# A change to a kernel

A Trainium2 kernel in raw Bass. Each change is traced through the code before it is run; then its result is given, and at the end why.

## The inputs

The reference program's inputs, by name, type and shape:

~~~text
x: float32 [12500, 128]
src: int32 [200000]
dst: int32 [200000]
edge_attr_4: float32 [200000, 4]
edge_attr_64: float32 [200000, 64]
edge_weight: float32 [200000]
node_vec1: float32 [12500, 1]
L0_gnn_W_self: float32 [128, 128]
L0_gnn_b_self: float32 [128]
L0_gnn_W_neigh: float32 [128, 128]
L0_gnn_b_neigh: float32 [128]
L0_gnn_scale: float32 [256]
L0_gnn_offset: float32 [256]
L1_gnn_W_sc0: float32 [32, 32]
L1_gnn_W_sc1: float32 [32, 32]
L1_gnn_W_l1_0: float32 [32, 32]
L1_gnn_W_l1_1: float32 [32, 32]
L1_gnn_W_fc1: float32 [64, 64]
L1_gnn_W_fc2: float32 [64, 128]
L1_gnn_W_l2_A0: float32 [32, 32]
L1_gnn_W_l2_B0: float32 [32, 32]
L1_gnn_W_l2_C1: float32 [32, 32]
L1_gnn_W_l2_D1: float32 [32, 32]
L1_gnn_W_l3_A: float32 [32, 1]
L1_gnn_W_l3_B: float32 [32, 1]
~~~

## The kernel

This version passes the check below. Parts that the changes do not touch are left out, as marked.

~~~python
import concourse.bass as bass
from concourse import mybir
from contextlib import ExitStack
F32 = mybir.dt.float32
I32 = mybir.dt.int32
ALU = mybir.AluOpType
ACT = mybir.ActivationFunctionType
AX = mybir.AxisListType
P = 128
N = 12500
E = 200000
D = 128
MUL = 32
# ... lines 14 to 16 left out
TS = 2 * TH
SG = 2 * HE
NSG = -(-E // SG)
# ... lines 20 to 22 left out
NH = 2 * NSG
IDLE = TWICE // HE * TH
W = 40
NT = max(N + W + 4, -(-N // 512) * 512)
FAR = 1.0e6
NP = P
CB = 4
# ... lines 30 to 41 left out
UN = 4
TR = 8
HC = 2
HB = NP * HC
NHB = -(-N // HB)
HLAST = (N - (NHB - 1) * HB) // HC
def sweep(eng, body, first, last, lo, hi, ring=UN):
# ... lines 49 to 55 left out
def at(s, q, j, back, ring=UN):
    return s - back, q + (j - back) // ring, (j - back) % ring
def settle(eng, mark):
    eng.sem_inc(mark, 1)
def done(eng, signal, step, back=0):
    if not isinstance(step, int) or step >= back:
        eng.wait_ge(signal, step - back + 1)
def uses(eng, signal, rnd, each):
    if not isinstance(rnd, int) or rnd > 0:
        eng.wait_ge(signal, rnd * each)
def refine(dve, v, r0, t, r, steps, m):
    dve.scalar_tensor_tensor(out=t[:, 0, :], in0=r0, scalar=-0.5, in1=v, op0=ALU.mult, op1=ALU.mult).then_inc(steps, 1)
    dve.wait_ge(steps, m * 3 + 1)
    dve.tensor_tensor(t[:, 1, :], t[:, 0, :], r0, ALU.mult).then_inc(steps, 1)
    dve.wait_ge(steps, m * 3 + 2)
    dve.scalar_tensor_tensor(out=r, in0=t[:, 1, :], scalar=1.5, in1=r0, op0=ALU.add, op1=ALU.mult).then_inc(steps, 1)
    dve.wait_ge(steps, m * 3 + 3)
def graph_layers(nc, a, out):
    with ExitStack() as ctx:
        def sb(name, shape, dt=F32):
            return ctx.enter_context(nc.sbuf_tensor(name, shape, dt))
        def sem(name):
            return ctx.enter_context(nc.semaphore(name))
        def bank(name, shape, scope):
            return scope.enter_context(nc.psum_tensor(name, shape, F32))
# ... lines 81 to 89 left out
        base = sb("base", [P, NH])
        base_i = sb("base_i", [1, NH], I32)
        lower = sb("lower", [P, P])
        spare = sb("spare", [P, 1])
        npass_i = sb("npass_i", [1, 1], I32)
        nsum_i = sb("nsum_i", [1, 1], I32)
        iota_f = sb("iota_f", [P, P])
        ident = sb("ident", [P, P])
        ones = sb("ones", [P, P])
        self_wT = sb("self_wT", [P, D])
        neigh_wT = sb("neigh_wT", [P, D])
# ... lines 101 to 107 stand in the diff
        attr_s = sb("attr_s", [NP, NB * CB])
        attr_h = sb("attr_h", [NP, NHB * HC])
        ZPART = NPAD * D // P // ZSPLIT
        assert ZPART * ZSPLIT * P == NPAD * D
        early = ctx.enter_context(ExitStack())
        offs = early.enter_context(nc.sbuf_tensor("offs_s", [P, D], F32))
        zeros = early.enter_context(nc.sbuf_tensor("zeros", [P, ZPART], F32))
        dst0 = early.enter_context(nc.sbuf_tensor("dst0", [P, NH, TH], F32))
# ... lines 116 to 123 stand in the diff
        e64_p = early.enter_context(nc.sbuf_tensor("e64_first", [P, NPRE, TS, EF], F32))
        first_ld = [sem(f"first_groups_ld{i}") for i in range(NPRE)]
        with ExitStack() as s0:
            def tmp(name, shape, dt=F32):
                return s0.enter_context(nc.sbuf_tensor(name, shape, dt))
# ... lines 129 to 148 left out
            ps_w = bank("ps_w", [P, 2, D], s0)
# ... lines 150 to 163 left out
            with nc.Block() as block:
                @block.sync
                def _(sp):
# ... lines 167 to 171 left out
                    for g in range(NPRE):
# ... lines 173 to 175 left out
                        sp.dma_start(srow_p[:, g, :],
                                     a["src"][of_g].rearrange("(o e) -> o e", o=1).to_broadcast([P, SG])).then_inc(first_ld[g], 16)
# ... lines 178 to 193 left out
                    sp.dma_start(attr_r[NB - 1:NB, 0:PLAST, :].rearrange("b p c -> b (p c)"),
                                 a["node_vec1"][(NB - 1) * BN:N].rearrange("(b n) o -> b (n o)", b=1)).then_inc(wts_in, 16)
                    sp.dma_start(attr_rh[0:NHB - 1, :, :].rearrange("b p c -> b (p c)"),
                                 a["node_vec1"][0:(NHB - 1) * HB].rearrange("(b n) o -> b (n o)", b=NHB - 1)).then_inc(wts_in, 16)
                    sp.dma_start(attr_rh[NHB - 1:NHB, 0:HLAST, :].rearrange("b p c -> b (p c)"),
                                 a["node_vec1"][(NHB - 1) * HB:N].rearrange("(b n) o -> b (n o)", b=1)).then_inc(wts_in, 16)
# ... lines 200 to 209 left out
                def _(pool):
# ... lines 211 to 217 left out
                    pool.memset(ident[:, :], 0.0).then_inc(idn, 1)
# ... lines 219 to 225 left out
                def _(dve):
                    step = 0
                    def link(ins):
                        nonlocal step
                        step += 1
                        ins.then_inc(step0, 1)
                        dve.wait_ge(step0, step)
# ... lines 233 to 247 left out
                    dve.tensor_tensor(diag[:, :, :], ident[0:98, None, 0:98].to_broadcast([98, 4, 98]),
                                      ext[:, 0, :, None].to_broadcast([98, 4, 98]), ALU.mult).then_inc(diag_d, 1)
                    dve.tensor_reduce(span1[:, :], span[:, :], AX.X, ALU.max).then_inc(span_d, 1)
# ... lines 251 to 293 left out
                def _(pe):
# ... lines 295 to 304 left out
                    pe.transpose(ps_s[:, :], span1[:, :], ident[0:98, 0:98]).then_inc(span_t, 1)
# ... lines 306 to 328 left out
        def live_sg(s):
            return not isinstance(s, int) or 0 <= s < NSG
        def live_self(b):
            return not isinstance(b, int) or 0 <= b < NHB
        assert NHB * UN == NSG
        with ExitStack() as s2:
            def tmp(name, shape, dt=F32):
                return s2.enter_context(nc.sbuf_tensor(name, shape, dt))
            def sem(name):
                return s2.enter_context(nc.semaphore(name))
# ... lines 339 to 344 left out
            hot = tmp("hot0", [P, 2, TS, W])
# ... lines 346 to 385 left out
            w_in, w_scaled = sem("late_w_in"), sem("late_w_scaled")
            s_keep = sem("self_keep")
            s_tr, s_xT, s_mm, s_relu = sem("self_tr"), sem("self_xT"), sem("self_mm"), sem("self_relu")
            s_stat, s_var, s_cen, s_hn, s_add, s_sd = (sem("self_stat"), sem("self_var"), sem("self_cen"), sem("self_hn"),
                                                       sem("self_add"), sem("self_sd"))
            s_rs, s_nw, s_res = sem("self_rs"), sem("self_nw"), sem("self_res")
# ... lines 392 to 397 stand in the diff
                return q if j < NPRE else q + 1
            assert IDLE % NTAB == 0 and IDLE % 2 == 0
            npass = nc.values_load(npass_i[0:1, 0:1], min_val=1, max_val=N // W + 1)
            with nc.Fori(0, npass):
                with nc.Block() as block:
                    @block.sync
                    def _(sp):
                        def loads(s, q, j):
                            b0 = sp.value_load(near_i[0:1, bass.ds(s * 2, 1)], min_val=0, max_val=N - W)
                            b1 = sp.value_load(near_i[0:1, bass.ds(s * 2 + 1, 1)], min_val=0, max_val=N - W)
# ... lines 408 to 412 left out
                            if not is_first(s):
                                sp.dma_start(src_s[:, j, :].rearrange("p (h k) -> p h k", h=2),
                                             edges_of(a["src"], e0, False)).then_inc(ld[j], 16)
                                sp.dma_start(srow_s[:, j, :],
                                             a["src"][bass.ds(e0, SG)].rearrange("(o e) -> o e", o=1).to_broadcast([P, SG])).then_inc(ld[j], 16)
                                sp.dma_start(ew_s[:, j, :].rearrange("p (h k) -> p h k", h=2),
                                             edges_of(a["edge_weight"], e0, False)).then_inc(ld[j], 16)
                            sp.dma_start(xw_s[:, j, 0, :], a["x"][bass.ds(b0, W), :]).then_inc(xw_ld[j], 16)
                            sp.dma_start(xw_s[:, j, 1, :], a["x"][bass.ds(b1, W), :]).then_inc(xw_ld[j], 16)
# ... lines 422 to 425 left out
                        def self_rows(t, n, b):
                            return t[bass.ds(b * HB, n * HC), :].rearrange("(p c) d -> p (c d)", c=HC)
                        def self_used(b):
                            return HLAST if isinstance(b, int) and b == NHB - 1 else NP
                        def late_weights():
                            n = 0
                            def put(to, fro):
                                nonlocal n
                                sp.dma_start(to, fro).then_inc(w_in, 16)
                                n += 16
                            for r in range(2):
                                put(fc2_w[EF * r:EF * (r + 1), D * r:D * (r + 1)], a["L1_gnn_W_fc2"])
# ... lines 438 to 453 stand in the diff
                            if live_sg(s):
                                loads(s, q, j)
                                if j == 2:
                                    done(sp, s_xT, q, 1)
# ... lines 458 to 460 left out
                            if j == 3 and live_self(q - 2):
# ... lines 462 to 470 left out
                        for i in range(UN):
                            sp.wait_ge(hid_st[i], 16 * len(range(i, NSG, UN)))
                        sp.wait_ge(res_st, 16 * NHB)
                    @block.vector
                    def _(dve):
                        def self_statistics(b):
# ... lines 477 to 486 left out
                            dve.tensor_scalar(var[:, :], mv[:, :, 1], 1e-9, None, ALU.add).then_inc(s_var, 1)
                        def self_result(b):
# ... lines 489 to 492 left out
                            for c in range(HC):
                                last = dve.tensor_scalar(hn[:, c, :], h[:, c, :], mv[:, c, 0:1], rs[:, c:c + 1],
                                                         ALU.subtract, ALU.mult)
                            last.then_inc(s_cen, 1)
                            done(dve, s_cen, b)
                            dve.tensor_tensor(hn[:, :, :], hn[:, :, :], vecs[0:NP, 0, None, :].to_broadcast([NP, HC, D]),
                                              ALU.mult).then_inc(s_hn, 1)
                            done(dve, s_hn, b)
                            done(dve, s_keep, b)
                            dve.tensor_tensor(hn[:, :, :], hn[:, :, :], x_keep[:, :, :], ALU.add).then_inc(s_add, 1)
                            done(dve, s_add, b)
                            uses(dve, res_st, b, 16)
# ... lines 505 to 525 stand in the diff
                                edge_part(s, q, j)
                            if isinstance(s, int) and s == NSG - 1:
                                late_weights()
                            if j == 1 and live_self(q - 1):
                                self_statistics(q - 1)
                            if j == 2 and live_self(q - 1):
                                self_result(q - 1)
                        def edge_part(s, q, j):
# ... lines 534 to 567 left out
                            dve.tensor_scalar(away[:, 0, :], srcf[:, :], -1.0, spare[:, 0:1], ALU.mult, ALU.add).then_inc(n_away, 1)
                            done(dve, n_before, s)
                            done(dve, n_away, s)
                            dve.scalar_tensor_tensor(out=away[:, 1, :], in0=before[:, :], scalar=1.0, in1=away[:, 0, :],
                                                     op0=ALU.min, op1=ALU.mult).then_inc(n_away2, 1)
                            done(dve, n_away2, s)
                            done(dve, n_scat, s, 3)
                            dve.tensor_tensor(to_i[:, j, :], away[:, 1, :], srcf[:, :], ALU.add).then_inc(n_to, 1)
                            done(dve, e_sig, s)
                            uses(dve, hid_st[j], q, 16)
                            dve.scalar_tensor_tensor(out=hid[:, j, :, :], in0=sig[:, k, :, :], scalar=1.679,
                                                     in1=ps_h[k][:, :, :], op0=ALU.mult, op1=ALU.mult).then_inc(e_hid, 1)
                        sweep(dve, body, 0, NSG + 3, 4, 192)
                        dve.tensor_scalar(base[:, :], base[:, :], float(W), None, ALU.add).then_inc(n_bases, 1)
# ... lines 582 to 584 left out
                        dve.tensor_scalar(near0[:, :], base[:, :], float(N - W), None, ALU.min).then_inc(n_bases, 1)
                        dve.wait_ge(n_bases, 3)
                        dve.scalar_tensor_tensor(out=dst0[:, :, :], in0=past[:, :, :], scalar=FAR, in1=dst0[:, :, :],
                                                 op0=ALU.mult, op1=ALU.add).then_inc(n_bases, 1)
# ... lines 589 to 642 left out
                    def _(act):
                        def body(s, q, j):
                            m, r, i = at(s, q, j, 1)
                            if live_sg(m):
# ... lines 647 to 650 left out
                                act.copy(vals[:, i, TH:TS, :], ps_v[1][:, :, :]).then_inc(n_vals, 1)
                            if live_sg(s):
# ... lines 653 to 655 left out
                                act.copy(eT[:, k, :, :], ps_t[:, :, :]).then_inc(e_eT, 1)
# ... lines 657 to 659 left out
                                act.copy(near[:, k, TH:TS, :], ps_n[1][:, :, :]).then_inc(n_near, 1)
# ... lines 661 to 663 left out
                            if j == 3 and live_self(q):
                                uses(act, x_ld, q + 1, 16)
                                done(act, s_add, q, 1)
                                act.copy(x_keep[:, :, :], x_in[:, :, :]).then_inc(s_keep, 1)
                                done(act, s_tr, q)
                                done(act, s_mm, q, 1)
                                act.copy(xT[:, :, :], ps_self[:, 0, :, 0:NP]).then_inc(s_xT, 1)
# ... lines 671 to 680 left out
                    def _(pool):
                        def adds_so_far(i, s, t):
                            return (s - 1) * PER + t // NTAB + len(range(i, TS, HEAD) if i < HEAD else ())
                        def body(s, q, j):
# ... lines 685 to 687 left out
                            for t in range(IDLE if isinstance(s, int) and s == NSG - 1 else 0, TS):
# ... lines 689 to 697 left out
                                pool.indirect_dma_start(
                                    out=sums_d[i], out_offset=bass.IndirectOffsetOnAxis(ap=to_i[:, j, t:t + 1], axis=0),
                                    in_=vals[:, j, t, :], in_offset=None, compute_op=ALU.add).then_inc(added[i], 16)
                        sweep(pool, body, 0, NSG, 4, 192)
                        for i in range(NTAB):
                            pool.wait_ge(added[i], 16 * (adds_so_far(i, NSG, 0) - IDLE // NTAB))
                        pool.dma_reset(range(min(x.num for x in added), max(x.num for x in added) + 1))
                nums = sorted(x.num for x in sems0)
# ... lines 706 to 713 stand in the diff
        e4_ld = [sem(f"e_e4_ld{i}") for i in range(UN)]
        hid_ld = [sem(f"e_hid_ld{i}") for i in range(UN)]
# ... lines 716 to 726 stand in the diff
            def tmp(name, shape, dt=F32):
                return s3.enter_context(nc.sbuf_tensor(name, shape, dt))
            b_in = tmp("b_in", [NP, UN, CB, D])
            t_in = tmp("t_in", [NP, TR, CB, D])
# ... lines 731 to 763 left out
            with nc.Block() as block:
# ... lines 765 to 777 left out
                def _(pool):
                    pool.memset(blank[:, :], 0.0).then_inc(m_blank, 1)
                    def body(b, q, j):
                        for t in range(1, NTAB):
                            m, r, i = at(b, q, j, 2 * t - 1, TR)
                            if live(m):
# ... lines 784 to 788 left out
                                pool.dma_start(flat(t_in[0:used(m), i, :, :]), rows_of(sums_d[t], m),
                                               accum_op=ALU.add).then_inc(t_acc[i], 16)
                        m, r, i = at(b, q, j, 10, TR)
                        r, i = quad(r, i)
                        if live(m):
                            done(pool, m_cen, m)
                            done(pool, m_x1, m, 2)
                            pool.tensor_tensor(y[:, i % 2, :, :], h[:, i % 2, :, :],
                                               vecs[0:NP, 1, None, :].to_broadcast([NP, CB, D]), ALU.mult).then_inc(m_hs, 1)
                            done(pool, m_hs, m)
                            uses(pool, b_ld[i], r + 1, 16)
                            pool.tensor_tensor(y[:, i % 2, :, :], y[:, i % 2, :, :], b_in[:, i, :, :], ALU.add).then_inc(m_y, 1)
# ... lines 801 to 838 left out
                def _(act):
# ... lines 840 to 846 left out
                    def body(b, q, j):
                        if live(b):
                            act.copy(clear[:, bass.ds(b * (2 * NT // NB), 2 * NT // NB)], blank[:, :]).then_inc(cleared, 1)
                            done(act, m_sum, b)
                            done(act, m_mm, b, 2)
                            act.copy(nT[:, j % 2, :, :], ps_n[:, :, 0:NP]).then_inc(m_nT, 1)
# ... lines 853 to 860 left out
                        if live(m):
                            done(act, m_tr, m)
                            done(act, m_f, m, 2)
                            act.copy(x1T[:, i % 2, :, :], ps_t[:, :, 0:NP]).then_inc(m_x1T, 1)
# ... lines 865 to 870 left out
                        if live(m):
                            done(act, m_f, m)
                            uses(act, pk_st[i], r, 32)
                            for c in range(CB):
                                act.activation(pack[:, i, c, 1, :], ps_f[i % 2][:, c, 0:D], ACT.Copy,
                                               scale=attr_s[:, bass.ds(m * CB + c, 1)])
                                last = act.activation(f_sb[:, i, c, :], ps_f[i % 2][:, c, D:2 * D], ACT.Copy,
                                                      scale=attr_s[:, bass.ds(m * CB + c, 1)])
# ... lines 879 to 883 left out
                def _(dve):
                    def statistics(m, rows, which, eps):
# ... lines 886 to 895 left out
                        dve.tensor_scalar(var[:, which, :], mv[:, which, :, 1], eps, None, ALU.add).then_inc(m_var[which], 1)
# ... lines 897 to 921 left out
        with ExitStack() as s4:
            def tmp(name, shape, dt=F32):
                return s4.enter_context(nc.sbuf_tensor(name, shape, dt))
            src_s = tmp("src_e", [P, UN, TS], I32)
            e4_s = tmp("e4_s", [P, UN, TS, 4])
            hid = tmp("hid_e", [P, UN, TS // 2, P])
# ... lines 928 to 946 stand in the diff
            o_sb = tmp("o_sb", [NP, HC, D])
            th = tmp("th", [NP, HC])
            k2 = tmp("k2", [NP, HC])
            over = tmp("over", [NP, HC])
# ... lines 951 to 969 left out
            with nc.Block() as block:
                @block.vector
                def _(dve):
                    dve.tensor_copy(base[:, :], base0[:, :])
                    dve.tensor_copy(base_i[:, :], base0[0:1, :]).then_inc(clear_d, 1)
                    dve.wait_ge(clear_d, 1)
                    dve.wait_ge(cleared, NB)
            npass = nc.values_load(nsum_i[0:1, 0:1], min_val=1, max_val=N // W + 2)
            with nc.Fori(0, npass):
                with nc.Block() as block:
                    @block.sync
                    def _(sp):
                        def body(s, q, j):
                            e0 = first_edge(sp, s)
                            uses(sp, gath[j], q, 16 * TS)
                            settle(sp, passed)
                            done(sp, e_hot, s, UN)
                            done(sp, e_fc2, s, UN)
                            sp.dma_start(src_s[:, j, :].rearrange("p (h k) -> p h k", h=2),
                                         edges_of(a["src"], e0, False)).then_inc(src_ld[j], 16)
                            sp.dma_start(hid[:, j, :, :].rearrange("p t e -> p (t e)"), hid_d[bass.ds(s * P, P), :]).then_inc(hid_ld[j], 16)
                            sp.dma_start(e4_s[:, j, :, :].rearrange("p (h k) e -> p h (k e)", h=2),
                                         edges_of(a["edge_attr_4"], e0, True)).then_inc(e4_ld[j], 16)
                        sweep(sp, body, 0, NSG, 4, 192)
                    @block.gpsimd
                    def _(pool):
                        def body(s, q, j):
                            uses(pool, src_ld[j], q + 1, 16)
                            done(pool, e_prod, s, UN)
                            settle(pool, passed)
                            for t in range(idle_tiles(s), TS):
                                pool.indirect_dma_start(
                                    out=fg[:, j, t, :], out_offset=None, in_=f_d,
                                    in_offset=bass.IndirectOffsetOnAxis(ap=src_s[:, j, t:t + 1], axis=0)).then_inc(gath[j], 16)
                        sweep(pool, body, 0, NSG, 4, 192)
                        for i in range(UN):
                            pool.wait_ge(gath[i], 16 * (TS * len(range(i, NSG, UN)) - (IDLE if i == (NSG - 1) % UN else 0)))
                        pool.dma_reset(range(min(x.num for x in gath), max(x.num for x in gath) + 1))
                    @block.tensor
                    def _(pe):
                        def body(s, q, j):
                            if live_sg(s):
                                k = j % 2
                                uses(pe, hid_ld[j], q + 1, 16)
                                done(pe, e_prod, s, 2)
                                for t in range(TS // 2):
                                    last = pe.matmul(ps_w[k][:, 2 * t:2 * t + 2, :, :], hid[:, j, t, :], fc2_w[:, :],
                                                     start=True, stop=True)
                                last.then_inc(e_fc2, 1)
# ... lines 1019 to 1054 stand in the diff
                        def body(s, q, j):
                            if live_sg(s):
                                k = j % 2
                                uses(act, e4_ld[j], q + 1, 16)
# ... lines 1059 to 1075 stand in the diff
                                uses(act, g_out, hb, 16)
                                for c in range(HC):
                                    last = act.activation(o_sb[:, c, :], y[:, c, :], ACT.Identity,
                                                          bias=nb[:, c:c + 1], scale=rs[:, c:c + 1])
                                last.then_inc(g_o, 1)
                            if j == 0 and live_self(q - 3):
                                done(act, g_arg, q - 3)
                                done(act, g_t, q - 3, 1)
                                act.activation(trig[:, :, :], r1[:, :, :], ACT.Sin).then_inc(g_trig, 1)
                            if j == 1 and live_self(q - 4):
                                hb = q - 4
                                done(act, g_o, hb)
                                act.dma_start(half_rows(out, hb, half_used(hb)),
                                              o_sb[0:half_used(hb), :, :].rearrange("p c d -> p (c d)")).then_inc(g_out, 16)
                            if j == 2 and live_self(q - 2):
                                done(act, g_t, q - 2, 1)
                                act.dma_start(xs_in[:, :, :, :].rearrange("p c g d -> p (c g d)"),
                                              half_rows(xs_d, q - 2, NP)).then_inc(g_xs, 16)
                            if j == 2 and live_self(q - 3):
                                done(act, g_var, q - 3)
                                done(act, g_rs, q - 3, 1)
                                act.activation(sd[:, :], var[:, :], ACT.Sqrt).then_inc(g_sd, 1)
                        sweep(act, body, 0, END, FIRST, 192)
# ... lines 1099 to 1117 stand in the diff
                            for n, part in enumerate(TWO_PI):
                                link(4 + n, dve.scalar_tensor_tensor(out=th[:, :], in0=k2[:, :], scalar=-part, in1=th[:, :],
                                                                     op0=ALU.mult, op1=ALU.add))
                            link(7, dve.tensor_scalar(r1[:, 0, :], th[:, :], PI, -PI, ALU.min, ALU.max))
                            link(8, dve.tensor_scalar(th[:, :], th[:, :], 1.5707963267948966, None, ALU.add))
                            link(9, dve.tensor_scalar(over[:, :], th[:, :], PI, -6.283185307179586, ALU.is_gt, ALU.mult))
                            link(10, dve.tensor_tensor(th[:, :], th[:, :], over[:, :], ALU.add))
                            link(11, dve.tensor_scalar(r1[:, 1, :], th[:, :], PI, -PI, ALU.min, ALU.max))
                            settle(dve, g_arg)
                        def combined(hb):
                            done(dve, g_trig, hb)
                            dve.tensor_tensor(sin_a[:, :], trig[:, 0, :], attr_h[:, bass.ds(hb * HC, HC)], ALU.mult).then_inc(g_sin, 1)
                            dve.wait_ge(g_sin, hb * 2 + 1)
                            dve.tensor_scalar(sin_a[:, :], sin_a[:, :], 1.0 / 32.0, None, ALU.mult).then_inc(g_sin, 1)
                            uses(dve, g_xs, hb + 1, 16)
                            for c in range(HC):
                                last = dve.scalar_tensor_tensor(out=t_sb[:, c, :], in0=xs_in[:, c, 1, :],
                                                                scalar=trig[:, 1, c:c + 1], in1=xs_in[:, c, 0, :],
                                                                op0=ALU.mult, op1=ALU.add)
                            last.then_inc(g_t, 1)
                            done(dve, g_t, hb)
                            dve.wait_ge(g_sin, hb * 2 + 2)
# ... lines 1140 to 1146 stand in the diff
                            done(dve, g_y, hb)
                            for c in range(HC):
                                last = dve.bn_stats(st6[:, c, :], y[:, c, :])
                            last.then_inc(g_st, 1)
                            dve.wait_ge(g_st, hb * 2 + 1)
# ... lines 1152 to 1155 left out
                            dve.wait_ge(g_st, hb * 2 + 2)
                            done(dve, g_sd, hb, 1)
                            dve.tensor_scalar(var[:, :], mv[:, :, 1], 1e-5, None, ALU.add).then_inc(g_var, 1)
                        def normalised(hb):
                            done(dve, g_sd, hb)
                            dve.reciprocal(r0[:, :], sd[:, :]).then_inc(g_rs, 1)
                            done(dve, g_rs, hb)
                            refine(dve, var[:, :], r0[:, :], nw, rs[:, :], g_nw, hb)
                            dve.scalar_tensor_tensor(out=nb[:, :], in0=mv[:, :, 0], scalar=-1.0,
                                                     in1=rs[:, :], op0=ALU.mult, op1=ALU.mult).then_inc(g_nb, 1)
                        def body(s, q, j):
                            if live_sg(s):
                                k = j % 2
                                done(dve, e_raw, s, 1)
                                dve.tensor_tensor(rel[:, :, :], dstf[:, bass.ds(s * 2, 2), :],
                                                  base[:, bass.ds(s * 2, 2), None].to_broadcast([P, 2, TH]),
# ... lines 1172 to 1207 stand in the diff
                                dve.tensor_copy(staged[:, :, :], table[:, :, bass.ds((q - 2) * HB, HB)]).then_inc(g_stage, 1)
                            if j == 3 and live_self(q - 2):
                                angle(q - 2)
                            if j == 1 and live_self(q - 3):
                                combined(q - 3)
                            if j == 3 and live_self(q - 3):
                                normalised(q - 3)
                        sweep(dve, body, 0, END, FIRST, 192)
                        dve.tensor_scalar(base[:, :], base[:, :], float(W), None, ALU.add).then_inc(e_bases, 1)
                        dve.wait_ge(e_bases, 1)
                        dve.tensor_scalar(base_i[:, :], base[0:1, :], float(N), None, ALU.min).then_inc(e_bases, 1)
                        dve.wait_ge(e_bases, 2)
# ... lines 1220 to 1239 left out
~~~

## The check

Each version is built for the chip and then run in the instruction-level simulator with its race detector on. The run must end, and the outputs must be finite and agree with the reference within bounds. A version can fail by a data race, a semaphore race, a deadlock, NaN or inf, wrong values, a read of memory that it has not written, or a refusal by the build. The simulator fills memory that was never written with NaN and refuses most reads of bytes that still belong to an earlier tile.

## Change 1, to the kernel above

~~~diff
--- before.py
+++ after.py
@@ -101,7 +101,7 @@
         node_w = sb("node_w", [P, 2 * D])
         fc1_w = sb("fc1_w", [P, 2 * EF])
         fc2_w = sb("fc2_w", [P, 2 * D])
-        lin_w = sb("lin_w", [P, 5, D])
+        lin_w = sb("lin_w", [P, 2, D + 1])
         bias4 = sb("bias4", [1, 2, CB, D])
         vecs = sb("vecs", [P, 4, D])
         attr = sb("attr", [NP, NB * CB])
@@ -116,8 +116,7 @@
         near0 = early.enter_context(nc.sbuf_tensor("near0", [P, NH], F32))
         near_i = early.enter_context(nc.sbuf_tensor("near_i", [1, NH], I32))
         sc_f = early.enter_context(nc.sbuf_tensor("sc_f", [P, D], F32))
-        lin_f = early.enter_context(nc.sbuf_tensor("lin_f", [P, 4, D], F32))
-        ang_f = early.enter_context(nc.sbuf_tensor("ang_f", [P, 1], F32))
+        lin_f = early.enter_context(nc.sbuf_tensor("lin_f", [P, 2, D + 1], F32))
         src_p = early.enter_context(nc.sbuf_tensor("src_first", [P, NPRE, TS], I32))
         srow_p = early.enter_context(nc.sbuf_tensor("srow_first", [P, NPRE, SG], I32))
         ew_p = early.enter_context(nc.sbuf_tensor("ew_first", [P, NPRE, TS], F32))
@@ -392,6 +391,7 @@
             sems0 = [w_in, w_scaled, x_ld, res_st, s_tr, s_xT, s_mm, s_relu, s_stat, s_var, s_keep, s_cen, s_hn, s_add, s_sd, s_rs, s_nw, s_res] + ld + xw_ld + added + e64_ld + hid_st + [e_tr, e_eT, e_fc1, e_sig, e_hid] + [n_srcf, n_rel, n_hot, n_same, n_before, n_away, n_away2, n_to, n_psn, n_near,
                                           n_psv, n_vals, n_scat, n_bases]
             PER = TS // NTAB
+            LATE = 20
             def is_first(s):
                 return isinstance(s, int) and s < NPRE
             def loads_so_far(q, j):
@@ -438,16 +438,16 @@
                             put(node_w[0:MUL, D:D + MUL], a["L1_gnn_W_l1_0"])
                             put(sc_f[0:MUL, 0:MUL], a["L1_gnn_W_sc0"])
                             put(lin_f[0:MUL, 0, 0:MUL], a["L1_gnn_W_l2_A0"])
-                            put(ang_f[0:MUL, 0:1], a["L1_gnn_W_l3_A"])
+                            put(lin_f[0:MUL, 0, D:D + 1], a["L1_gnn_W_l3_A"])
+                            put(lin_f[3 * MUL:D, 1, 0:MUL], a["L1_gnn_W_l2_B0"])
+                            put(lin_f[3 * MUL:D, 1, D:D + 1], a["L1_gnn_W_l3_B"])
                             for d in range(3):
                                 c = MUL * (d + 1)
                                 put(node_w[MUL + d:D:3, D + c:D + c + MUL], a["L1_gnn_W_l1_1"])
                                 put(sc_f[MUL + d:D:3, c:c + MUL], a["L1_gnn_W_sc1"])
                                 put(lin_f[c:c + MUL, 0, c:c + MUL], a["L1_gnn_W_l2_D1"])
-                                put(lin_f[0:MUL, d + 1, c:c + MUL], a["L1_gnn_W_l2_C1"])
-                                put(lin_f[c:c + MUL, d + 1, 0:MUL], a["L1_gnn_W_l2_B0"])
-                                put(ang_f[c:c + MUL, 0:1], a["L1_gnn_W_l3_B"])
-                            assert n == 16 * 24
+                                put(lin_f[c - MUL:c, 1, c:c + MUL], a["L1_gnn_W_l2_C1"])
+                            assert n == 16 * LATE
                         def body(s, q, j):
                             if isinstance(s, int) and s == NSG - UN:
                                 late_weights()
@@ -505,21 +505,16 @@
                             dve.tensor_tensor(res[:, :, :], hn[:, :, :], offs[:, None, :].to_broadcast([NP, HC, D]),
                                               ALU.add).then_inc(s_res, 1)
                         def late_weights():
-                            dve.wait_ge(w_in, 16 * 24)
-                            for d in range(3):
-                                c = MUL * (d + 1)
-                                dve.tensor_scalar(lin_f[c:c + MUL, d + 1, 0:MUL], lin_f[c:c + MUL, d + 1, 0:MUL],
-                                                  3.0 ** -0.5, None, ALU.mult)
-                                dve.tensor_scalar(ang_f[c:c + MUL, 0:1], ang_f[c:c + MUL, 0:1],
-                                                  3.0 ** -0.5, None, ALU.mult)
+                            dve.wait_ge(w_in, 16 * LATE)
+                            dve.tensor_scalar(lin_f[3 * MUL:D, 1, :], lin_f[3 * MUL:D, 1, :], 3.0 ** -0.5, None, ALU.mult)
                             dve.tensor_scalar(fc2_w[:, :], fc2_w[:, :], 1.0 / 8.0, None, ALU.mult).then_inc(w_scaled, 1)
                             dve.wait_ge(w_scaled, 1)
                             dve.tensor_copy(node_w[:, 0:MUL], sc_f[:, 0:MUL])
                             dve.tensor_copy(node_w[:, MUL:D].rearrange("p (w d) -> p d w", d=3),
                                             sc_f[:, MUL:D].rearrange("p (d w) -> p d w", d=3))
-                            dve.tensor_copy(lin_w[:, 4, :], ang_f[:, 0:1].to_broadcast([P, D]))
-                            dve.tensor_copy(lin_w[:, 0:4, 0:MUL], lin_f[:, :, 0:MUL])
-                            dve.tensor_copy(lin_w[:, 0:4, MUL:D].rearrange("p k (w d) -> p k d w", d=3),
+                            dve.tensor_copy(lin_w[:, :, 0:MUL], lin_f[:, :, 0:MUL])
+                            dve.tensor_copy(lin_w[:, :, D:D + 1], lin_f[:, :, D:D + 1])
+                            dve.tensor_copy(lin_w[:, :, MUL:D].rearrange("p k (w d) -> p k d w", d=3),
                                             lin_f[:, :, MUL:D].rearrange("p k (d w) -> p k d w", d=3))
                         def body(s, q, j):
                             if live_sg(s):
@@ -706,8 +701,7 @@
                 assert nums == list(range(nums[0], nums[0] + len(nums)))
                 nc.all_engine_barrier(sems_to_clear=range(nums[0], nums[0] + len(nums)))
         early.close()
-        g_stage, g_tr, g_lin, g_th, g_arg, g_trig = (sem("g_stage"), sem("g_tr"), sem("g_lin"), sem("g_th"), sem("g_arg"),
-                                                     sem("g_trig"))
+        g_stage, g_tr, g_th, g_arg, g_trig = sem("g_stage"), sem("g_tr"), sem("g_th"), sem("g_arg"), sem("g_trig")
         g_xs, g_sin, g_t, g_y, g_st, g_var = sem("g_xs"), sem("g_sin"), sem("g_t"), sem("g_y"), sem("g_st"), sem("g_var")
         g_sd, g_rs, g_nw, g_nb, g_o, g_out = sem("g_sd"), sem("g_rs"), sem("g_nw"), sem("g_nb"), sem("g_o"), sem("g_out")
         src_ld = [sem(f"e_src_ld{i}") for i in range(UN)]
@@ -716,11 +710,12 @@
         gath = [sem(f"e_gath{i}") for i in range(UN)]
         e_fc2 = sem("e_fc2")
         e_rel, e_raw, e_hot, e_prod = sem("e_rel"), sem("e_raw"), sem("e_hot"), sem("e_prod")
-        e_seg, e_sums, e_lin, e_add1, e_add = sem("e_seg"), sem("e_sums"), sem("e_lin"), sem("e_add1"), sem("e_add")
+        e_vec, e_dir, e_dot = sem("e_vec"), sem("e_dir"), sem("e_dot")
+        e_seg, e_add1, e_add = sem("e_seg"), sem("e_add1"), sem("e_add")
         e_bases, clear_d = sem("e_bases"), sem("e_clear")
         sems1 = src_ld + e4_ld + hid_ld + gath + [e_fc2, e_rel, e_raw, e_hot, e_prod,
-                                                  e_seg, e_sums, e_lin, e_add1, e_add, e_bases,
-                                                  g_stage, g_tr, g_lin, g_th, g_arg, g_trig, g_xs, g_sin, g_t, g_y,
+                                                  e_vec, e_dir, e_dot, e_seg, e_add1, e_add, e_bases,
+                                                  g_stage, g_tr, g_th, g_arg, g_trig, g_xs, g_sin, g_t, g_y,
                                                   g_st, g_var, g_sd, g_rs, g_nw, g_nb, g_o, g_out]
         table = sb("table", [P, 2, NT])
         with ExitStack() as s3:
@@ -928,19 +923,14 @@
             fg = tmp("fg", [P, UN, TS, D])
             rel = tmp("rel1", [P, 2, TH])
             raw = tmp("raw", [P, 2, TS, W])
-            hot = tmp("hot1", [P, 2, TS, 4, W])
+            hot = tmp("hot1", [P, 2, TS, W])
+            vec = tmp("vec", [P, TS, 3, MUL])
+            spread = tmp("spread", [P, TS, 4, MUL])
             prod = tmp("prod", [P, 2, TS, 2, D])
-            sums = tmp("sums", [P, 2, 2, 4, W])
-            sums_a = tmp("sums_a", [P, 2, 2, W])
             ps_w = [bank(f"ps_ew{i}", [P, TS, 4, MUL], s4) for i in range(2)]
-            ps_u = [bank(f"ps_eu{i}", [P, 2, 4, W], s4) for i in range(2)]
-            ps_cb = [bank(f"ps_ec{i}", [P, 512], s4) for i in range(2)]
-            ps_c = [ps_cb[i][:, 0:4 * W].rearrange("p (g h w) -> p g h w", g=2, h=2) for i in range(2)]
-            ps_lin = ps_cb[0][:, 4 * W:4 * W + HB].rearrange("p (c d) -> p c d", c=HC)
-            ps_ang = ps_cb[0][:, 4 * W + HB:4 * W + HB + HC]
-            assert HB == HC * D
+            ps_u = [bank(f"ps_eu{i}", [P, 2, 2, W], s4) for i in range(2)]
+            ps_lin = bank("ps_lin", [NP, HC, D + 1], s4)
             staged = tmp("staged", [P, 2, HB])
-            lin = tmp("lin_g", [NP, HC, D])
             xs_in = tmp("xs_in", [NP, HC, 2, D])
             t_sb = tmp("t_sb", [NP, HC, D])
             y = tmp("y_g", [NP, HC, D])
@@ -1019,36 +1009,24 @@
                             m, r, i = at(s, q, j, 1)
                             if live_sg(m):
                                 k = i % 2
+                                done(pe, e_hot, m)
                                 done(pe, e_prod, m)
-                                done(pe, e_hot, m)
-                                done(pe, e_sums, m, 2)
+                                done(pe, e_add, m, 2)
                                 for t in range(TS):
                                     hf = t // TH
-                                    pe.matmul(ps_u[k][:, hf, 0, :], prod[:, k, t, 0, :], hot[:, k, t, 0, :],
+                                    pe.matmul(ps_u[k][:, hf, 0, :], prod[:, k, t, 0, :], hot[:, k, t, :],
                                               start=(t == 0), stop=False, skip_group_check=True)
-                                    last = pe.matmul(ps_u[k][:, hf, 1:4, :], prod[:, k, t, 1, :], hot[:, k, t, 1:4, :],
+                                    last = pe.matmul(ps_u[k][:, hf, 1, :], prod[:, k, t, 1, :], raw[:, k, t, :],
                                                      start=False, stop=(t == TS - 1), skip_group_check=True)
                                 last.then_inc(e_seg, 1)
-                            m, r, i = at(s, q, j, 2)
                             if j == 2 and live_self(q - 2):
                                 done(pe, g_stage, q - 2)
-                                done(pe, e_add, m if live_sg(m) else NSG + i, 2)
-                                done(pe, g_lin, q - 2, 1)
+                                done(pe, g_y, q - 2, 1)
                                 for c in range(HC):
-                                    pe.transpose(ps_lin[:, c, :], staged[:, 0, c:HB:HC], ident[:, :])
-                                for c in range(HC):
-                                    last = pe.transpose(ps_ang[:, c:c + 1], staged[0:1, 1, c:HB:HC], ident[0:1, 0:1])
+                                    for g in range(2):
+                                        last = pe.matmul(ps_lin[:, c, :], staged[:, g, c:HB:HC], lin_w[:, g, :],
+                                                         start=(g == 0), stop=(g == 1))
                                 last.then_inc(g_tr, 1)
-                            if live_sg(m):
-                                k = i % 2
-                                done(pe, e_sums, m)
-                                done(pe, e_add, m, 2)
-                                if j == 0 and live_self(q - 3):
-                                    done(pe, g_lin, q - 3)
-                                for c in range(4):
-                                    pe.matmul(ps_c[k][:, 0, :, :], lin_w[:, c, :], sums[:, k, :, c, :], start=(c == 0), stop=(c == 3))
-                                last = pe.matmul(ps_c[k][:, 1, :, :], lin_w[:, 4, :], sums_a[:, k, :, :], start=True, stop=True)
-                                last.then_inc(e_lin, 1)
                         sweep(pe, body, 0, END, FIRST, 192)
                     @block.scalar
                     def _(act):
@@ -1059,17 +1037,9 @@
                                 done(act, e_raw, s)
                                 done(act, e_seg, s, 2)
                                 for t in range(TS):
-                                    for c in range(4):
-                                        last = act.activation(hot[:, k, t, c, :], raw[:, k, t, :], ACT.Copy,
-                                                              scale=e4_s[:, j, t, c:c + 1])
+                                    last = act.activation(hot[:, k, t, :], raw[:, k, t, :], ACT.Copy,
+                                                          scale=e4_s[:, j, t, 0:1])
                                 last.then_inc(e_hot, 1)
-                            m, r, i = at(s, q, j, 1)
-                            if live_sg(m):
-                                done(act, e_seg, m)
-                                done(act, e_lin, m, 2)
-                                for c in range(4):
-                                    act.copy(sums_a[MUL * c:MUL * (c + 1), i % 2, :, :], ps_u[i % 2][MUL * c:MUL * (c + 1), :, c, :])
-                                act.copy(sums[:, i % 2, :, :, :], ps_u[i % 2][:, :, :, :]).then_inc(e_sums, 1)
                             if j == 0 and live_self(q - 4):
                                 hb = q - 4
                                 done(act, g_nb, hb)
@@ -1099,19 +1069,14 @@
                         act.wait_ge(g_out, 16 * NHB)
                     @block.vector
                     def _(dve):
-                        def from_sums(hb):
-                            done(dve, g_tr, hb)
-                            done(dve, g_y, hb, 1)
-                            dve.tensor_copy(lin[:, :, :], ps_lin[:, :, :])
-                            done(dve, g_trig, hb, 1)
-                            dve.tensor_scalar(th[:, :], ps_ang[:, :], 0.1, None, ALU.mult).then_inc(g_lin, 1)
                         def angle(hb):
                             def link(i, ins):
                                 ins.then_inc(g_th, 1)
                                 dve.wait_ge(g_th, hb * ANGLE + i)
-                            done(dve, g_lin, hb)
+                            done(dve, g_tr, hb)
+                            done(dve, g_trig, hb, 1)
                             at_h = attr_h[:, bass.ds(hb * HC, HC)]
-                            link(1, dve.scalar_tensor_tensor(out=th[:, :], in0=th[:, :], scalar=1.0 / 32.0, in1=at_h,
+                            link(1, dve.scalar_tensor_tensor(out=th[:, :], in0=ps_lin[:, :, D], scalar=0.1 / 32.0, in1=at_h,
                                                              op0=ALU.mult, op1=ALU.mult))
                             link(2, dve.tensor_scalar(k2[:, :], th[:, :], 0.15915494309189535, ROUND, ALU.mult, ALU.add))
                             link(3, dve.tensor_scalar(k2[:, :], k2[:, :], ROUND, None, ALU.subtract))
@@ -1140,7 +1105,7 @@
                             settle(dve, passed)
                             done(dve, g_o, hb, 1)
                             for c in range(HC):
-                                last = dve.scalar_tensor_tensor(out=y[:, c, :], in0=lin[:, c, :],
+                                last = dve.scalar_tensor_tensor(out=y[:, c, :], in0=ps_lin[:, c, 0:D],
                                                                 scalar=sin_a[:, c:c + 1], in1=t_sb[:, c, :],
                                                                 op0=ALU.mult, op1=ALU.add)
                             last.then_inc(g_y, 1)
@@ -1172,36 +1137,50 @@
                                                   ALU.subtract).then_inc(e_rel, 1)
                                 done(dve, e_rel, s)
                                 done(dve, e_hot, s, 2)
+                                done(dve, e_seg, s, 2)
                                 dve.tensor_tensor(raw[:, k, :, :], iota_f[:, None, 0:W].to_broadcast([P, TS, W]),
                                                   rel[:, :, :].rearrange("p h k -> p (h k)")[:, :, None].to_broadcast([P, TS, W]),
                                                   ALU.is_equal).then_inc(e_raw, 1)
-                                done(dve, e_fc2, s)
+                            m, r, i = at(s, q, j, 2)
+                            if live_sg(m):
+                                b0 = dve.value_load(base_i[0:1, bass.ds(m * 2, 1)], min_val=0, max_val=N)
+                                b1 = dve.value_load(base_i[0:1, bass.ds(m * 2 + 1, 1)], min_val=0, max_val=N)
+                                done(dve, e_seg, m)
+                                done(dve, e_add, m, 1)
+                                to = table[:, :, bass.ds(b0, W)]
+                                dve.tensor_tensor(to, ps_u[i % 2][:, 0, :, :], to, ALU.add).then_inc(e_add1, 1)
+                                done(dve, e_add1, m)
+                                to = table[:, :, bass.ds(b1, W)]
+                                dve.tensor_tensor(to, ps_u[i % 2][:, 1, :, :], to, ALU.add).then_inc(e_add, 1)
+                            if live_sg(s):
+                                uses(dve, e4_ld[j], q + 1, 16)
                                 if idle_tiles(s):
                                     dve.wait_ge(gath[j], 16 * (TS * (q + 1) - IDLE))
                                 else:
                                     uses(dve, gath[j], q + 1, 16 * TS)
-                                for g in range(2):
-                                    dve.tensor_tensor(prod[:, k, :, g, 0:MUL], ps_w[k][:, :, g, :], fg[:, j, :, 0:MUL], ALU.mult)
-                                    last = dve.tensor_tensor(
-                                        prod[:, k, :, g, MUL:D].rearrange("p t (d u) -> p t d u", d=3),
-                                        ps_w[k][:, :, 2 + g, None, :].to_broadcast([P, TS, 3, MUL]),
-                                        fg[:, j, :, MUL:D].rearrange("p t (d u) -> p t d u", d=3), ALU.mult)
-                                last.then_inc(e_prod, 1)
-                            m, r, i = at(s, q, j, 3)
-                            if live_sg(m):
-                                b0 = dve.value_load(base_i[0:1, bass.ds(m * 2, 1)], min_val=0, max_val=N)
-                                b1 = dve.value_load(base_i[0:1, bass.ds(m * 2 + 1, 1)], min_val=0, max_val=N)
-                                done(dve, e_lin, m)
-                                if j == 3 and live_self(q - 2):
-                                    from_sums(q - 2)
-                                done(dve, e_add, m, 1)
-                                to = table[:, :, bass.ds(b0, W)]
-                                dve.tensor_tensor(to, ps_c[i % 2][:, :, 0, :], to, ALU.add).then_inc(e_add1, 1)
-                                done(dve, e_add1, m)
-                                to = table[:, :, bass.ds(b1, W)]
-                                dve.tensor_tensor(to, ps_c[i % 2][:, :, 1, :], to, ALU.add).then_inc(e_add, 1)
-                            elif j == 3 and live_self(q - 2):
-                                from_sums(q - 2)
+                                attrs = e4_s[:, j, :, 1:4, None].to_broadcast([P, TS, 3, MUL])
+                                done(dve, e_dot, s, 1)
+                                dve.tensor_tensor(vec[:, :, :, :], fg[:, j, :, MUL:D].rearrange("p t (d u) -> p t d u", d=3),
+                                                  attrs, ALU.mult).then_inc(e_vec, 1)
+                                done(dve, e_prod, s, 1)
+                                dve.tensor_tensor(spread[:, :, 0:3, :],
+                                                  fg[:, j, :, None, 0:MUL].to_broadcast([P, TS, 3, MUL]),
+                                                  attrs, ALU.mult).then_inc(e_dir, 1)
+                                done(dve, e_vec, s)
+                                dve.tensor_reduce(spread[:, :, 3, :], vec[:, :, :, :].rearrange("p t d u -> p t u d"),
+                                                  AX.X, ALU.add).then_inc(e_dot, 1)
+                                done(dve, e_fc2, s)
+                                dve.tensor_tensor(prod[:, k, :, 0, 0:MUL], ps_w[k][:, :, 0, :], fg[:, j, :, 0:MUL], ALU.mult)
+                                dve.tensor_tensor(prod[:, k, :, 0, MUL:D].rearrange("p t (d u) -> p t d u", d=3),
+                                                  ps_w[k][:, :, 2, None, :].to_broadcast([P, TS, 3, MUL]),
+                                                  fg[:, j, :, MUL:D].rearrange("p t (d u) -> p t d u", d=3), ALU.mult)
+                                done(dve, e_dir, s)
+                                dve.tensor_tensor(prod[:, k, :, 1, 0:3 * MUL].rearrange("p t (d u) -> p t d u", d=3),
+                                                  ps_w[k][:, :, 1, None, :].to_broadcast([P, TS, 3, MUL]),
+                                                  spread[:, :, 0:3, :], ALU.mult)
+                                done(dve, e_dot, s)
+                                dve.tensor_tensor(prod[:, k, :, 1, 3 * MUL:D], ps_w[k][:, :, 3, :],
+                                                  spread[:, :, 3, :], ALU.mult).then_inc(e_prod, 1)
                             if j == 0 and live_self(q - 2):
                                 done(dve, e_add, m if live_sg(m) else NSG - 1)
                                 done(dve, g_tr, q - 2, 1)
~~~

### Trace

1. The hunks in order.
   - `lin_w` becomes [P, 2, D + 1].
   - `lin_f` takes the same shape and `ang_f` goes.
   - `LATE = 20` is added. The late loads no longer target `ang_f`, and the `w_in` count changes.
   - The DVE `late_weights` scales rows 96 to 127 of `lin_f` and copies into `lin_w`.
   - `g_lin`, `e_sums` and `e_lin` go. `e_vec`, `e_dir` and `e_dot` come and are listed in `sems1`.
   - `hot` loses its four-way axis. `vec` and `spread` are new, `sums`, `sums_a` and `lin` go, `ps_u` shrinks, and `ps_lin` is its own tensor.
   - PE: the second segment matmul reads `raw`, and the linear step runs per node block.
   - ACT: only component 0 of `e4_s` is read, and the copies out of PSUM go.
   - DVE: `angle` and `combined` read `ps_lin`. The table add moves to lag 2, and `e4_s[:, j, :, 1:4]` is now read by DVE.

2. Late weight count. Before the loop there are two `fc2_w` puts, `node_w`, `sc_f`, `lin_f` A0, A, B0 and B: 8. The loop makes 3 × 4 = 12. The total is 20, so `assert n == 16 * LATE` holds, and DVE waits for 320. The scaled rows 96:128 of group 1 hold B0 and column D; C1 sits in rows 0:96. Column D of group 0 beyond row 31 needs an initial zero, and the line that clears `lin_f` is left out, so nothing is concluded against it.

3. Algebra. The old g=1 channels were s·w1 and v·w3, weighted by e4 component d. The new product puts s·attr_d·w1 in rows 32d to 32d+31 and dot·w3 in rows 96 to 127. `lin_f[c - MUL:c, 1, c:c + MUL]` with c = 32, 64, 96 meets the former. B0 with its 3^-0.5 meets the latter. The angle factor 0.1/32 equals the former two factors. Values agree.

4. PSUM. NHB = 49 gives NSG = 196 = ceil(200000/1024), so TH = 4 and TS = 8. Each `ps_w` is 8·128·4 = 4096 bytes, two banks, so the pair takes four. Each `ps_u` is 640 bytes and `ps_lin` is 2·129·4 = 1032 bytes, so with one bank each the total is seven of eight. In `ps_u` only t == 0, g = 0 starts; the Trainium skill's PSUM page says that clears the bank's bits, so the other slices overwrite first and add later. In `ps_lin` the c = 1 start clears bits of a finished c = 0 group, whose data stays. Sound.

5. Segment ring. Is `raw[k]` safe now that PE reads it? At s = 2, DVE waits `e_hot` >= 1 and `e_seg` >= 1, so both readers of `raw` at s = 0 are done. `prod[0]` at s = 2 falls under the same `e_seg` wait. `ps_u[0]` at m = 2 is rewritten after `done(pe, e_add, m, 2)`, e_add >= 1, which is the add of m = 0. Closed.

6. DVE temporaries. The vec write at s waits `e_dot` >= s, so the reduce of s-1 has finished. The spread write waits `e_prod` >= s, and the last prod instruction of s-1 is the last reader. The reduce waits `e_vec` >= s+1; the products wait `e_dir` and `e_dot`. `tensor_reduce` over the view [P, 8, 32, 3] gives [P, 8, 32], matching `spread[:, :, 3, :]`. Each DVE instruction has at most one PSUM tensor input. Closed by these waits.

7. Deadlock. At s, DVE needs seg of s-2, which PE issues in body s-1 from hot and prod of s-2, both earlier. PE at j == 2 needs `g_stage` of q-2 (DVE j == 0) and `g_y` of q-3 (DVE j == 1, `combined(q - 3)`), both before DVE's j == 2 body. `angle(q - 2)` at j == 3 needs `g_tr` from PE's j == 2 body. No cycle appears.

8. `ps_lin` lifetime. `angle` reads column D after `g_tr`; `combined` reads 0:D and raises `g_y`; PE rewrites after `done(pe, g_y, q - 2, 1)`. DVE runs strict FIFO, so that signal also covers the earlier angle read.

9. `e4_s`. The write is `sp.dma_start(e4_s[:, j, ...])`, ring UN = 4. Readers are now ACT (component 0) and DVE (`attrs`, in the vec and spread instructions). Read after write: `uses(dve, e4_ld[j], q + 1, 16)` covers the arrival. Is the refill held until DVE has read? Take s = 4, j = 0, q = 1. SP waits:
   - `uses(sp, gath[j], q, 16 * TS)`: gath[0] >= 128, so the gathers of s = 0 have landed.
   - `done(sp, e_hot, s, UN)`: e_hot >= 1, ACT has finished hot of 0.
   - `done(sp, e_fc2, s, UN)`: e_fc2 >= 1, PE has finished the weights of 0.
   `settle(sp, passed)` only increments.

10. Does any of these imply DVE's vec or spread of s = 0? The hot of 0 needs `e_raw` >= 1, and DVE raises `e_raw` before vec and spread in the same body. The fc2 of 0 waits on no prod at all. Pool's gathers of 0 do not wait on DVE's products. So after raw of 0, ACT, PE and Pool can all satisfy SP while DVE has still to issue or finish vec and spread of 0. In a middle trip, s = 100: e_hot >= 97 implies raw of 96 and, through DVE's order, the body of 95. e_fc2 >= 97 implies prod of 94. Gathers of 96 imply prod of 92. The spread of 96 remains unimplied. At s = 195 the same holds for slot 3 and s = 191.

11. Before the change ACT was the only printed reader of `e4_s`, and `e_hot` covered it. The diff adds the DVE reader but leaves the SP body, printed whole apart from helpers such as `first_edge`, without a wait on `e_dir`, `e_vec` or `e_prod`. The DMA write into `e4_s[:, j]` and DVE's reads of the same bytes four groups earlier are therefore unordered.

12. Weighing. The build shapes, counts, arithmetic and wait graph hold on the printed lines. The one fault is the missing write-after-read order on `e4_s`, present from s = 4 on. A race detector that looks at ordering should report it even if timing happens to keep the values right. The forecast is a data race between the SP load of `edge_attr_4` and the DVE `attrs` reads.

Verdict before the run: it fails with a data race (chance of passing: 6 in 100).

### Result

The version failed with a data race.

~~~text
RaceCondition: Single-core race (core 0)
WRITE(e4_s) without proper synchronization with prior op READ(e4_s) which is DVE instruction #7481, but this WRITE is only synchronized with DVE instructions through #7479. The current op is SDMA packets on HWDGE queue of SP (qSPDynamicHW) engines 0,1,2,3,4,5,6,7,8,9,10,11,12,13,14,15 (#1569 on engine 0).
Prior Instruction I-7146 : DVE TensorTensor out=[dt.float32@spread_set:[[1024, 128], [128, 8], [1, 96]]] in=[dt.float32@fg_set:[[4096, 128], [128, 8], [0, 3], [1, 32]], dt.float32@e4_s_set+1:[[128, 128], [4, 8], [1, 3], [0, 32]]] op=AluOpType.mult  update:S[e_dir]++1
Current Instruction I-5494 :  SP DMACopy out=[dt.float32@e4_s_set:[[128, 128], [16, 2], [1, 16]], R64[SP_bcreg0_lo:SP_bcreg0_hi]] in=[dt.float32@in_edge_attr_4_set:R[SP_tmp_5492][[16, 128], [2048, 2], [1, 16]], R64[SP_bcreg0_lo:SP_bcreg0_hi]] queue=qSPDynamicHW mode=Copy oob_is_err=True cce_op=AluOpType.bypass single_packet=False ant_dge_precooked=True  update:S[e_e4_ld0]+=16
~~~

## Trying a fix

Step 11 found this. Its unguarded reader is I-7146, DVE #7481, the `spread` product that raises `e_dir`; the SP load I-5494 into slot 0 is ordered only through #7479. SP needs a wait on `e_dir`, which also follows the `vec` read.

~~~diff
--- before.py
+++ after.py
@@ -976,4 +976,5 @@
                             done(sp, e_hot, s, UN)
                             done(sp, e_fc2, s, UN)
+                            done(sp, e_dir, s, UN)
                             sp.dma_start(src_s[:, j, :].rearrange("p (h k) -> p h k", h=2),
                                          edges_of(a["src"], e0, False)).then_inc(src_ld[j], 16)
~~~

At group s SP now waits until `e_dir` has counted group s - 4, so both `attrs` reads precede the refill. Pool already waits for `e_prod` of s - 4, a later DVE signal, before its gathers of s, so no new cycle appears. `e_dir` stands in `sems1`, and one engine raises it. The remaining risk is a second fault in the node-block steps, hidden by the early stop, or in a left-out line. Chance of passing: 88 in 100.

The patched version passed the check.

The pass confirms that the missing wait was the whole failure under this check; the patched version was not run on a chip. The patch cures the fault and leaves the change whole. The wait stands before all three loads, so those of `src_s` and `hid` are held as well, though the `e4_s` refill alone needs it. The printed lines show no other place to mend.

## Why change 1 failed

The rule that decides the case is in the message: a write needs synchronization with the prior read. The Trainium skill's big-picture page calls unsynced concurrent access to the same memory a real hazard, so a chip could read new attributes under a late DVE; not run.

In the kernel before the change the same SP waits sufficed, because ACT alone read `e4_s`, and `e_hot` ended those reads.

The trace in hindsight. Steps 9 to 11 decided it, and they hold: "The spread of 96 remains unimplied" names the same kind of read on the same slot as the message, which prints no group number. The recount agrees: at s = 4 the waits are 128, 1 and 1; at s = 100 `e_hot` >= 97 reaches the raw of 96 and, through DVE's order, the product of 95, `e_fc2` >= 97 reaches the product of 94, and the gathers reach that of 92. The `lin_f` clearing that step 2 left open, and the banks, lifetimes and wait graph of steps 4 to 8, pass the check in the patched version, where one SP wait is the only addition.

To carry over. When a change gives a DMA-filled ring slot a new reader, check that the refill's waits imply that reader's completion; a signal the same engine raises earlier in its body, such as `e_raw`, does not.
